# Expert stage: producing the scatter row indices on GpSimd instead of VectorE, with the store loop reordered around it

A Trainium2 kernel in raw Bass, reviewed for correctness before it was run.

## The reference

~~~python
import numpy as np
import jax
import jax.numpy as jnp
def _softmax(x, axis=-1):
    return jax.nn.softmax(x, axis=axis)
def _gelu(x):
    return jax.nn.gelu(x, approximate=True)
def _silu(x):
    return jax.nn.silu(x)
def _sigmoid(x):
    return jax.nn.sigmoid(x)
def _layernorm(x, axis=-1, eps=1e-05):
    m = jnp.mean(x, axis=axis, keepdims=True)
    v = jnp.var(x, axis=axis, keepdims=True)
    return (x - m) / jnp.sqrt(v + eps)
def _scatter_add(tgt, idx, src, axis=0):
    return tgt.at[idx].add(src)
def _segment_sum(src, seg, n):
    return jax.ops.segment_sum(src, seg, n)
kernel_name = 'mk_decoder_postln_d1_seqx_r4_ecc4c3'
def setup_inputs(seed: int=0):
    np.random.seed(seed)
    _w = jnp.asarray
    def _rec_inputs():
        import jax
        import jax.numpy as jnp
        _rk = jax.random.key(seed)
        x = -0.0003929 + 0.9999 * jax.random.normal(jax.random.fold_in(_rk, 1), (32, 256, 256), jnp.float32)
        _lenS = 256 - jax.random.randint(jax.random.fold_in(_rk, 7), (32,), 0, max(1, 256 // 4) + 1, jnp.int32)
        _lenS2 = 120 - jax.random.randint(jax.random.fold_in(_rk, 8), (32,), 0, max(1, 120 // 4) + 1, jnp.int32)
        _ctx_1024P = jax.random.normal(jax.random.fold_in(_rk, 11), (32, 16, 256), jnp.float32)
        _ctx_1024c = jax.random.dirichlet(jax.random.fold_in(_rk, 511), 0.3 * jnp.ones((16,), jnp.float32), (32, 120))
        _ctx_1024t = jnp.einsum('bsk,bkd->bsd', _ctx_1024c, _ctx_1024P)
        _ctx_1024t = _ctx_1024t * jax.lax.rsqrt(jnp.mean(jnp.square(_ctx_1024t)) + 1e-12) * 0.953939
        ctx_1024 = 2.81802e-05 + 1.00001 * (_ctx_1024t + 0.3 * jax.random.normal(jax.random.fold_in(_rk, 611), (32, 120, 256), jnp.float32))
        fside_1xSxS2_0 = 0.000675642 + 1.00031 * jax.random.normal(jax.random.fold_in(_rk, 12), (1, 256, 120), jnp.float32)
        return (x, ctx_1024, fside_1xSxS2_0)
    x, ctx_1024, fside_1xSxS2_0 = _rec_inputs()
    def _L0_attn_setup():
        import jax, jax.numpy as jnp
        import numpy as np
        DIM_IN, DIM_K, DIM_V, NH = (256, 256, 256, 16)
        DK, DV = (DIM_K // NH, DIM_V // NH)
        key = jax.random.key(seed)
        kx, kq, kk, kv = jax.random.split(key, 4)
        x = jax.random.normal(kx, (4, 512, DIM_IN), dtype=jnp.float32)
        Wq = jax.random.normal(kq, (DIM_K, DIM_IN), dtype=jnp.float32) / np.sqrt(DIM_IN)
        Wk = jax.random.normal(kk, (DK, DIM_IN), dtype=jnp.float32) / np.sqrt(DIM_IN)
        Wv = jax.random.normal(kv, (DV, DIM_IN), dtype=jnp.float32) / np.sqrt(DIM_IN)
        return {'x': x, 'Wq': Wq, 'Wk': Wk, 'Wv': Wv}
    _L0_attn_all = _L0_attn_setup()
    _L0_attn_in = {k: v for k, v in _L0_attn_all.items() if k in ('Wq', 'Wk', 'Wv')}
    del _L0_attn_all
    def _L0_xattn_setup():
        import jax, jax.numpy as jnp
        import numpy as np
        import math
        D = 256
        B, S = (8, 512)
        def _proj(x, W1, b1, W2, b2):
            h = jnp.einsum('bsd,od->bso', x, W1) + b1
            return jnp.einsum('bsd,od->bso', h, W2) + b2
        key = jax.random.key(seed)
        ks = jax.random.split(key, 8)
        q = jax.random.normal(ks[0], (B, S, D), dtype=jnp.float32)
        k = jax.random.normal(ks[1], (B, S, D), dtype=jnp.float32)
        v1 = jax.random.normal(ks[2], (B, S, D), dtype=jnp.float32)
        mask = jax.random.normal(ks[3], (1, S, S), dtype=jnp.float32)
        lim = 1.0 / math.sqrt(D)
        W1 = jax.random.uniform(ks[4], (D, D), jnp.float32, -lim, lim)
        b1 = jax.random.uniform(ks[5], (D,), jnp.float32, -lim, lim)
        W2 = jax.random.uniform(ks[6], (D, D), jnp.float32, -lim, lim)
        b2 = jax.random.uniform(ks[7], (D,), jnp.float32, -lim, lim)
        return {'q': q, 'k': k, 'v1': v1, 'mask': mask, 'W1': W1, 'b1': b1, 'W2': W2, 'b2': b2}
    _L0_xattn_all = _L0_xattn_setup()
    _L0_xattn_in = {k: v for k, v in _L0_xattn_all.items() if k in ('W1', 'b1', 'W2', 'b2')}
    del _L0_xattn_all
    def _L0_ffn_setup():
        import jax, jax.numpy as jnp
        import numpy as np
        TOP_K = 2
        EPS = 1e-09
        key = jax.random.key(seed)
        ks = jax.random.split(key, 6)
        B, T, D, H, E = (4, 512, 256, 512, 8)
        x = jax.random.normal(ks[0], (B, T, D), dtype=jnp.float32)
        Wg = jax.random.normal(ks[1], (E, D), dtype=jnp.float32) * 0.02
        W1 = jax.random.normal(ks[2], (E, 2 * H, D), dtype=jnp.float32) * 0.02
        b1 = jax.random.normal(ks[3], (E, 2 * H), dtype=jnp.float32) * 0.02
        Wo = jax.random.normal(ks[4], (D, H), dtype=jnp.float32) * 0.02
        bo = jax.random.normal(ks[5], (D,), dtype=jnp.float32) * 0.02
        return {'x': x, 'Wg': Wg, 'W1': W1, 'b1': b1, 'Wo': Wo, 'bo': bo}
    _L0_ffn_all = _L0_ffn_setup()
    _L0_ffn_in = {k: v for k, v in _L0_ffn_all.items() if k in ('Wg', 'W1', 'b1', 'Wo', 'bo')}
    del _L0_ffn_all
    return {'x': x, 'ctx_1024': ctx_1024, 'fside_1xSxS2_0': fside_1xSxS2_0, 'L0_attn_Wq': _L0_attn_in['Wq'], 'L0_attn_Wk': _L0_attn_in['Wk'], 'L0_attn_Wv': _L0_attn_in['Wv'], 'L0_xattn_W1': _L0_xattn_in['W1'], 'L0_xattn_b1': _L0_xattn_in['b1'], 'L0_xattn_W2': _L0_xattn_in['W2'], 'L0_xattn_b2': _L0_xattn_in['b2'], 'L0_ffn_Wg': _L0_ffn_in['Wg'], 'L0_ffn_W1': _L0_ffn_in['W1'], 'L0_ffn_b1': _L0_ffn_in['b1'], 'L0_ffn_Wo': _L0_ffn_in['Wo'], 'L0_ffn_bo': _L0_ffn_in['bo']}
def reference(x, ctx_1024, fside_1xSxS2_0, L0_attn_Wq, L0_attn_Wk, L0_attn_Wv, L0_xattn_W1, L0_xattn_b1, L0_xattn_W2, L0_xattn_b2, L0_ffn_Wg, L0_ffn_W1, L0_ffn_b1, L0_ffn_Wo, L0_ffn_bo):
    import jax
    import jax.numpy as jnp
    def _L0_attn_ref(x, Wq, Wk, Wv):
        import jax, jax.numpy as jnp
        import numpy as np
        DIM_IN, DIM_K, DIM_V, NH = (256, 256, 256, 16)
        DK, DV = (DIM_K // NH, DIM_V // NH)
        B, S, _ = x.shape
        scale = 1.0 / np.sqrt(DK)
        q = (x @ Wq.T).reshape(B, S, NH, DK).transpose(0, 2, 1, 3)
        k = x @ Wk.T
        v = x @ Wv.T
        dist = jnp.einsum('bhqd,bkd->bhqk', q, k) * scale
        dist = jax.nn.softmax(dist, axis=-1)
        att = jnp.einsum('bhqk,bkd->bhqd', dist, v)
        return att.transpose(0, 2, 1, 3).reshape(B, S, DIM_V)
    def _L0_xattn_ref(q, k, v1, mask, W1, b1, W2, b2):
        import jax, jax.numpy as jnp
        import numpy as np
        import math
        D = 256
        B, S = (8, 512)
        def _proj(x, W1, b1, W2, b2):
            h = jnp.einsum('bsd,od->bso', x, W1) + b1
            return jnp.einsum('bsd,od->bso', h, W2) + b2
        qp = _proj(q, W1, b1, W2, b2)
        kp = _proj(k, W1, b1, W2, b2)
        scale = 1.0 / math.sqrt(qp.shape[-1])
        qk = jnp.einsum('bqd,bkd->bqk', qp, kp) * scale
        qk = qk + mask
        attn = jax.nn.softmax(qk, axis=-1)
        return jnp.einsum('bqk,bkd->bqd', attn, v1)
    def _L0_ffn_ref(x, Wg, W1, b1, Wo, bo):
        import jax, jax.numpy as jnp
        import numpy as np
        TOP_K = 2
        EPS = 1e-09
        E = Wg.shape[0]
        gate_logits = jnp.einsum('btd,ed->bte', x, Wg)
        gate_scores = jax.nn.softmax(gate_logits, axis=-1)
        topk_val, topk_idx = jax.lax.top_k(gate_scores, TOP_K)
        topk_val = topk_val / (topk_val.sum(axis=-1, keepdims=True) + EPS)
        comb = (jax.nn.one_hot(topk_idx, E, dtype=x.dtype) * topk_val[..., None]).sum(axis=-2)
        out = jnp.zeros_like(x)
        for e in range(E):
            h = jnp.einsum('btd,hd->bth', x, W1[e]) + b1[e]
            a, b = jnp.split(h, 2, axis=-1)
            g = a * jax.nn.sigmoid(b)
            eo = jnp.einsum('bth,dh->btd', g, Wo) + bo
            out = out + eo * comb[..., e:e + 1]
        return out
    x = _layernorm(x + _L0_attn_ref(x, L0_attn_Wq, L0_attn_Wk, L0_attn_Wv), axis=-1)
    x = _layernorm(x + _L0_xattn_ref(x, ctx_1024, ctx_1024, fside_1xSxS2_0, L0_xattn_W1, L0_xattn_b1, L0_xattn_W2, L0_xattn_b2), axis=-1)
    x = _layernorm(x + _L0_ffn_ref(x, L0_ffn_Wg, L0_ffn_W1, L0_ffn_b1, L0_ffn_Wo, L0_ffn_bo), axis=-1)
    return x
_drawn_inputs = setup_inputs
def setup_inputs(seed=0):
    import zlib
    import numpy as np
    out = dict(_drawn_inputs(seed))
    spreads = {}
    factors = {'L0_xattn_b1': 28.254, 'L0_xattn_b2': 24.952, 'L0_ffn_b1': 8.0, 'L0_ffn_bo': 2.713}
    for name, (base, spread) in spreads.items():
        noise = np.random.default_rng([zlib.crc32(name.encode()), seed]).standard_normal(out[name].shape)
        drawn = base * np.exp(spread * noise) if base else spread * noise
        out[name] = jnp.asarray(drawn.astype(out[name].dtype))
    for name, factor in factors.items():
        out[name] = (out[name] * factor).astype(out[name].dtype)
    return out
~~~

## The kernel before

This version passed the check below.

Parts that the change does not touch are left out, as marked.

~~~python
from contextlib import ExitStack
import numpy as np
import concourse.bass as bass
from concourse import mybir
F32 = mybir.dt.float32
BF16 = mybir.dt.bfloat16
F32R = mybir.dt.float32r
U32 = mybir.dt.uint32
ALU = mybir.AluOpType
ACT = mybir.ActivationFunctionType
AX = mybir.AxisListType
P = 128
EPS = 1e-5
GATE_EPS = 1e-9
QPART = (0, 1, 0, 1, 0, 2)
KROWS = 96
MROWS = 3
class Step:
    def __init__(self, j, r):
        self.j, self.r = j, r
    def back(self, k):
        return Step(self.j, self.r - k)
    @property
    def fixed(self):
        return isinstance(self.j, int)
    @property
# ... lines 27 to 43 left out
def attention(nc, ctx, io, dram):
    B, S, D = io["x"].shape
    SC = io["context"].shape[1]
    NH = 16
    DK = D // NH
    DC = D // P
    QC = S // P
    E = io["wg_t"].shape[1]
    UNITS = 16
    SELF_SCALE = DK ** -0.5
    CROSS_SCALE = D ** -0.5
    GROUP = 4 * SC
    NGROUP = B // 4
    STRIDE = dram["stride"]
    def sb(name, shape, dt=F32):
        return ctx.enter_context(nc.sbuf_tensor(name, shape, dt))
    def ps(name, shape, dt=F32):
        return ctx.enter_context(nc.psum_tensor(name, shape, dt))
    def sem(name):
        return dram["semaphores"].enter_context(nc.semaphore(name))
    base, ident, neg_half, neg_one, eps_c = (dram[k] for k in ("base", "ident", "neg_half", "neg_one", "eps_c"))
    ROW = D + E + 1
# ... lines 66 to 78 left out
    ZROWS = 4
    with nc.sbuf_tensor("pad", [P, 2 * E, ROW], F32) as pad, nc.sbuf_tensor("zeros", [P, dram["g_rows"].shape[1]], F32) as zeros:
# ... lines 81 to 83 left out
    with (nc.sbuf_tensor("w1", [P, DC, D], F32) as w1, nc.sbuf_tensor("w2t", [P, DC, D], F32) as w2t,
          nc.sbuf_tensor("wc", [P, DC, D], F32) as wc, nc.sbuf_tensor("gram", [P, DC, D], F32) as gram,
          nc.sbuf_tensor("ctx_t", [P, DC, 2, GROUP], F32) as ctx_t):
        pass
    PT = 8
# ... lines 89 to 172 left out
    def wait(eng, name, value):
        if isinstance(value, int) and value <= 0:
            return
        eng.wait_ge(sm[name], value)
    def done(b, per=1, k=None):
        k = per if k is None else k
        return per * b.n + k
# ... lines 180 to 293 left out
    def gpsimd(pool):
# ... lines 295 to 317 left out
        def expert_constants():
# ... lines 319 to 334 left out
            pool.dma_start(dram["lists"][E * STRIDE:E * STRIDE + E * P, :].rearrange("(k p) r -> p k r", p=P),
                           pad[:, E:, :]).then_inc(dram["pads_stored"], 16)
        def rstd(b, var, mv, vare, nmean, out, shift, ready, more=None):
            wait(pool, var, done(b))
            if more:
# ... lines 340 to 349 left out
        def dispatch(b, c):
            for k in range(2):
                pool.indirect_dma_start(
                    out=dram["lists"], out_offset=bass.IndirectOffsetOnAxis(
                        ap=slots[:, b.s2, 2 * c + k:2 * c + k + 1], axis=0),
                    in_=x2[:, b.s2, c, :], in_offset=None).then_inc(sm[f"dispatched{b.s2}"], 16)
        def step(t):
            b7, b6, b4 = t.back(7), t.back(6), t.back(4)
# ... lines 358 to 376 left out
            if active(b4):
                wait(pool, "att_normed", done(b4, 2))
                wait(pool, f"xres_loaded{b4.s2}", 16 * b4.half + 16)
                pool.tensor_tensor(y1[:, b4.s2], att[:, b4.s2], xres[:, b4.s2], ALU.add).then_inc(sm["y1_ready"], 1)
            if active(b7):
                dispatch(b7, 1)
# ... lines 383 to 396 left out
    def tensor(pe):
# ... lines 398 to 479 left out
        def step(t):
            b1, b2, b3, b4, b5, b6 = (t.back(k) for k in range(1, 7))
            for u in range(UNITS):
# ... lines 483 to 559 left out
                if u == 15 and active(b6):
                    wait(pe, "hot_ready", done(b6))
                    bank_read(bank_b, t, "counted")
                    h0, h1 = hotsum[:, b6.s2, 0, :], hotsum[:, b6.s2, 1, :]
                    mm(psB[:, 0:E], before[:, :], h0, start=True, stop=True)
                    mm(psB[:, E:2 * E], before[:, :], h1, start=True, stop=False)
                    mm(psB[:, E:2 * E], all_ones[:, :], h0, start=False, stop=True)
                    mm(psB[:, 2 * E:3 * E], all_ones[:, :], h0, start=True, stop=False)
# ... lines 568 to 580 left out
                if active(b3):
# ... lines 582 to 588 left out
                    if u % 4 == 1 and u > 4:
                        pv(b3, u // 4 - 1)
            if t.fixed and t.n == 0:
                fold_projections()
            for g in context_group(t, UNITS):
                map_contexts(g)
            if t.fixed and t.n == 2:
                wait(pe, "keymap_copied", 2 * NGROUP)
            if t.n == B + 5:
                keep_busy(80)
        pipeline(pe, step)
    def scalar(act):
        copy = nc.scalar.copy
        act.wait_ge(sm["consts_made"], 1)
        def round_w1(e):
            act.wait_ge(dram["w1_loaded"][e], 16)
            if e == 4:
                act.wait_ge(dram["rows_cleared"], 16 * (dram["g_rows"].shape[0] // (P * ZROWS)))
                act.wait_ge(dram["pads_stored"], 32)
            if e == 0:
# ... lines 609 to 640 left out
        def step(t):
            b2, b3, b4, b5, b6 = (t.back(k) for k in range(2, 7))
            for u in range(UNITS):
                for g in context_group(t, u):
                    copy_keymap(g)
                if u == 0 and active(b5) and not draining(t.back(1)):
                    wait(act, "y2_ready", done(b5.back(2)))
                    wait(act, "x1_transposed", done(b5.back(2)))
                    norm(x1, rstd1, shift1, y1, b5, "rstd1_ready", "x1_ready")
                if u == 2 and active(b4):
                    copy_att(b4, 1)
                if u == 2 and active(b5) and not draining(t):
                    wait(act, "x1_transposed", done(b5))
                    wait(act, "cross_scored", done(b5.back(2)))
                    copy(x1t[:, b5.s2].rearrange("p c s -> p (c s)"), psA[:, :]).then_inc(sm["x1t_copied"], 1)
                if u == 3 and active(t):
                    wait(act, "q_projected", done(t))
                    wait(act, "q_stored", done(t.back(2), 16))
                    copy(qpart[:, t.s2, 0].rearrange("p c s -> p (c s)"), psB[:, :]).then_inc(sm["q1_cast"], 1)
                if u == 4 and active(b6) and not draining(t):
                    wait(act, f"x2_stored{b6.s2}", 16 * b6.half)
                    wait(act, "x2_transposed", done(b6.back(2)))
                    wait(act, f"dispatched{b6.s2}", 2 * QC * 16 * b6.half)
                    norm(x2, rstd2, shift2, y2, b6, "rstd2_ready", "x2_ready")
                if u == 6 and active(b6) and not draining(t):
                    wait(act, "x2_transposed", done(b6))
                    wait(act, "gate_scored", done(b6.back(2)))
# ... lines 668 to 712 left out
                for e in rounds.get((t.n, u), ()):
                    round_w1(e)
            if t.fixed and t.n == 0:
                copy_projections()
            for g in context_group(t, UNITS):
                copy_keymap(g)
        pipeline(act, step)
    def vector(dve):
# ... lines 721 to 725 left out
        def copy_vectors():
            dve.wait_ge(sm["setup_loaded"], 16 * 6)
            dve.wait_ge(sm["c_product"], 1)
            v.tensor_tensor(cvec[:, :], psT[:, 0, 0:DC], b2c[:, :], ALU.add).then_inc(sm["wc_copied"], 1)
            dve.wait_ge(sm["wc_copied"], 2)
            v.tensor_copy(cvec_all[:, :, :], cvec[:, :].unsqueeze(2).to_broadcast([P, DC, P])
# ... lines 732 to 738 left out
        def copy_keybias(g):
            dve.wait_ge(sm["keymap_product"], g + 1)
            v.tensor_scalar(keybias[:, g * GROUP:(g + 1) * GROUP], psT[:, 0, 0:GROUP], c_dot_c[:, :], CROSS_SCALE,
                            ALU.add, ALU.mult
                            ).then_inc(sm["bias_copied"], 1)
        def stats(y, out, b, name):
# ... lines 745 to 764 left out
        def split_max(b, k):
# ... lines 766 to 772 left out
            if k == 1:
                v.tensor_tensor(r, m, part[:, 0], ALU.subtract).then_inc(sm["m_link"], 1)
            elif k == 2:
                v.tensor_copy(part[:, 1], r).then_inc(sm["m_link"], 1)
            else:
                v.tensor_tensor(part[:, 2], r, part[:, 1], ALU.subtract).then_inc(sm["m_split"], 1)
        def own_rstd(b, mv, vare, out, shift, var, ready, k):
            if k == 0:
                wait(dve, var, done(b))
                v.tensor_scalar(vare[:, b.s2], mv[:, b.s2, :, 1], EPS, None, ALU.add).then_inc(sm[ready], 1)
            else:
                wait(dve, ready, 3 * b.n + 2)
                v.scalar_tensor_tensor(shift[:, b.s2], mv[:, b.s2, :, 0], -1.0, out[:, b.s2], ALU.mult, ALU.mult
                                       ).then_inc(sm[ready], 1)
        def own_norm(x, rs, shift, y, b, ready, name):
            wait(dve, ready, done(b, 3))
            for c in range(QC):
                last = v.tensor_scalar(x[:, b.s2, c, 0:D], y[:, b.s2, c, :], rs[:, b.s2, c:c + 1], shift[:, b.s2, c:c + 1],
                                       ALU.mult, ALU.add)
            last.then_inc(sm[name], 1)
        def drain_slot(t, u):
# ... lines 794 to 832 left out
        def step(t):
# ... lines 834 to 836 left out
            for u in range(UNITS):
# ... lines 838 to 841 left out
                if u == 9 and active(b6):
                    wait(dve, "gate_max", done(b6))
                if u == 13 and active(b4) and not draining(t):
                    wait(dve, "stats1_ready", done(b4))
                if active(b1):
# ... lines 847 to 861 left out
                if u == 1 and active(b7):
                    wait(dve, "slot_link", 3 * b7.n + 2)
                    v.tensor_reduce(slotf[:, b7.s2], chosen[:, b7.s2], AX.X, ALU.add).then_inc(sm["slot_link"], 1)
                if 1 <= u <= 4 and active(b2):
                    split_max(b2, u - 1)
# ... lines 867 to 878 left out
                if u == 4 and active(b5):
# ... lines 880 to 882 left out
                    v.scalar_tensor_tensor(cscore[:, b5.s2], psA[:, 0:QC * SC].rearrange("p (c k) -> p c k", c=QC),
                                           CROSS_SCALE, mask_b[:, b5.s2], ALU.mult, ALU.add).then_inc(sm["score_link"], 1)
                if u == 5 and active(b5):
                    wait(dve, "score_link", done(b5))
                    v.tensor_reduce(cnegmax[:, b5.s2], cscore[:, b5.s2], AX.X, ALU.max, negate=True
                                    ).then_inc(sm["cross_masked"], 1)
                if u == 7 and active(b6):
                    wait(dve, "gate_scored", done(b6))
                    wait(dve, "gate_exp", done(b6.back(2)))
                    v.tensor_copy(logits[:, b6.s2], psB[:, 0:QC * E].rearrange("p (c e) -> p c e", c=QC)
                                  ).then_inc(sm["gate_link"], 1)
                if u == 8 and active(b4) and not draining(t):
                    att_reciprocal(b4, 0)
                if u == 8 and active(b6):
# ... lines 897 to 900 left out
                    last.then_inc(sm["gate_max"], 1)
                if u == 8 and active(b4) and not draining(t):
                    att_norm(b4, 0)
                if u == 9 and active(b6):
                    for c in range(QC):
                        last = v.max_index(topi[:, b6.s2, c, :], top[:, b6.s2, c, :], logits[:, b6.s2, c, :])
                    last.then_inc(sm["gate_link"], 1)
                if u == 10 and active(b4) and not draining(t):
                    att_reciprocal(b4, 1)
                if u == 10 and active(b6):
                    gate(2)
                    v.tensor_copy(topf[:, b6.s2], topi[:, b6.s2, :, 0:2]).then_inc(sm["gate_link"], 1)
                if u == 10 and active(b4) and not draining(t):
                    att_norm(b4, 1)
                if u == 10 and active(b6):
# ... lines 916 to 919 left out
                if u == 11 and active(b6):
                    gate(4)
                    wait(dve, "counted", done(b6.back(2)))
                    v.tensor_tensor(hotsum[:, b6.s2], hot[:, b6.s2, :, 0, :], hot[:, b6.s2, :, 1, :], ALU.add
                                    ).then_inc(sm["hot_ready"], 1)
                if u == 12 and active(t):
                    wait(dve, "kv_cast", done(t))
                    wait(dve, "k_split", done(t.back(2)))
                    v.tensor_tensor(krest[0:KROWS, t.s2], psB[0:KROWS, 0:S], kstack[0:KROWS, t.s4], ALU.subtract
                                    ).then_inc(sm["k_rest"], 1)
                if u == 12 and active(b4) and not draining(t):
                    wait(dve, "y1_ready", done(b4))
                    stats(y1, stats1, b4, "stats1_ready")
                if u == 12 and active(b6):
                    wait(dve, "gate_exp", done(b6))
                    v.scalar_tensor_tensor(gden[:, b6.s2], gsum[:, b6.s2], GATE_EPS, gtop[:, b6.s2, :, 0], ALU.mult,
                                           ALU.add).then_inc(sm["gate_link"], 1)
                if u == 13 and active(b4) and not draining(t):
                    moments(stats1, mv1, b4, "var1_ready")
                if u == 13 and active(b6):
                    gate(5)
                    v.tensor_tensor(gden[:, b6.s2], gden[:, b6.s2], gtop[:, b6.s2, :, 1], ALU.add
                                    ).then_inc(sm["gate_link"], 1)
                if u == 14 and active(t):
# ... lines 944 to 952 left out
                if u == 14 and active(b5):
                    wait(dve, "crec_ready", done(b5))
                    wait(dve, "cross_out", done(b5))
                    for c in range(QC):
                        last = v.scalar_tensor_tensor(y2[:, b5.s2, c, :], psA[:, c * D:(c + 1) * D],
                                                      crec[:, b5.s2, c:c + 1], x1[:, b5.s2, c, :], ALU.mult, ALU.add)
                    last.then_inc(sm["y2_ready"], 1)
                for _ in range(splits.get((t.n, u), 0)):
                    split_w1(v, dve, dram, halved)
                    halved += 1
            if t.fixed and t.n == 0:
                copy_vectors()
            for g in context_group(t, UNITS):
                copy_keybias(g)
            if active(b6):
# ... lines 968 to 972 left out
                last.then_inc(sm["comb_ready"], 1)
                if not b6.fixed or b6.n >= 2:
                    v.tensor_scalar(x2[:, b6.s2, :, D + E], x2[:, b6.s2, :, D + E], float(2 * S), None, ALU.add)
                wait(dve, "counted", done(b6))
                wait(dve, "slot_link", 3 * b6.n - 2)
                count = psB[:, 0:3 * E].rearrange("p (c e) -> p c e", e=E)
                now, then = base[:, b6.s2, :], base[:, 1 - b6.s2, :]
                v.tensor_tensor(place[:, b6.s2], count[:, 0:QC, :], now.unsqueeze(1).to_broadcast([P, QC, E]), ALU.add)
                v.tensor_tensor(then, count[:, QC, :], now, ALU.add).then_inc(sm["slot_link"], 1)
        pipeline(dve, step)
        return halved
    return {"sync": sync, "drained": drained, "gpsimd": gpsimd, "tensor": tensor, "scalar": scalar, "vector": vector}
def experts(nc, ctx, io, dram):
    base, ident, neg_half, neg_one, eps_c = (dram[k] for k in ("base", "ident", "neg_half", "neg_one", "eps_c"))
    number, listbase, upper = dram["number"], dram["listbase"], dram["upper"]
    T = dram["sum"].shape[0]
    D = io["x"].shape[2]
    E, _, H2 = io["f1_t"].shape
    H = H2 // 2
    DC, HC = D // P, H // P
    ROW = dram["lists"].shape[1]
    ID = D + E
    STRIDE = dram["stride"]
    TILES = 2 * T // P + E - 1
    QC = 2
    PAIRS = T // (QC * P)
    def sb(name, shape, dt=F32):
        return ctx.enter_context(nc.sbuf_tensor(name, shape, dt))
    def ps(name, shape, dt=F32):
        return ctx.enter_context(nc.psum_tensor(name, shape, dt))
# ... lines 1003 to 1007 left out
    with nc.sbuf_tensor("wo_raw", [P, HC, D], F32) as wo_raw:
# ... lines 1009 to 1012 left out
    ntile = sb("ntile", [P, E])
    below = sb("below", [P, E, E])
    upto = sb("upto", [P, E])
    skip = sb("skip", [P, E])
    with (nc.sbuf_tensor("gt_hi", [P, 2, HC * P], F32R) as gt_hi, nc.sbuf_tensor("gt_lo", [P, 2, HC * P], F32R) as gt_lo):
        pass
    past = sb("past", [P, TILES, E])
    past_skip = sb("past_skip", [P, TILES, E])
    rowf = sb("rowf", [P, TILES])
    expf = sb("expf", [P, TILES])
    row_tab = sb("row_tab", [P, TILES], I32)
    exp_tab = sb("exp_tab", [P, TILES], I32)
    turn = sb("turn", [P, TILES])
    turn_tab = sb("turn_tab", [P, TILES], I32)
    pad_tab = sb("pad_tab", [P, E], I32)
    xe = sb("xe", [P, 4, ROW])
    hb = sb("hb", [P, 2, H])
    sig = sb("sig", [P, 2, H])
    xet_hi = sb("xet_hi", [P, 2, DC * P], F32R)
    xet_lo = sb("xet_lo", [P, 2, DC * P], F32R)
    slot = sb("slot", [P, 4], U32)
    csum = sb("csum2", [P, 2, QC])
    stats = sb("stats3", [P, 4, QC, 6])
    mv = sb("mv3", [P, 4, QC, 2])
    vare = sb("vare3", [P, 4, QC])
    rstd = sb("rstd3", [P, 4, QC])
    nmean = sb("nmean3", [P, 4, QC])
    shift = sb("shift3", [P, 4, QC])
    psX = ps("psX", [P, 2, 512])
    psHa = ps("psHa", [P, 2, 512])
    psHb = ps("psHb", [P, 2, 512])
    psG = psHa
    psY = psHb
    names = ["pads_written", "table_link", "tables_ready", "turns_ready", "pads_placed",
             "xe_loaded0", "xe_loaded1", "xe_loaded2", "xe_loaded3",
             "x_transposed", "b_product", "a_product",
             "xet_rounded", "xet_split", "sig_ready",
             "hb_ready", "ha_ready", "g_ready", "g_stored0", "g_stored1", "g_stored2", "g_stored3",
             "rows_loaded0", "rows_loaded1", "rows_loaded2", "rows_loaded3",
             "x2_loaded0", "x2_loaded1", "x2_loaded2", "x2_loaded3",
             "g_transposed", "gt_rounded", "gt_split", "y_product", "csum_ready", "x2_biased", "y_ready",
             "stats3_ready", "var3_ready", "rstd3_ready", "normed",
             "result_stored0", "result_stored1", "result_stored2", "result_stored3"]
    sm = {n: dram["semaphores"].enter_context(nc.semaphore(n)) for n in names}
    def wait(eng, name, value):
        if isinstance(value, int) and value <= 0:
            return
        eng.wait_ge(sm[name], value)
    def done(i, per=1):
        return per * (i.n + 1)
    def ring(i):
        return 16 * (i.j + i.r // 4)
    def active(i, count=TILES):
        return not i.fixed or 0 <= i.n < count
    def pipeline(eng, step):
        for r in range(8):
            step(Step(0, r))
        with eng.Fori(2, TILES // 4) as j:
            for r in range(4):
                step(Step(j, r))
        for r in range(TILES % 4 + 3):
            step(Step(TILES // 4, r))
    def pair_pipeline(eng, step):
        for r in range(8):
            step(Step(0, r))
        with eng.Fori(2, PAIRS // 4) as j:
            for r in range(4):
                step(Step(j, r))
        for r in range(4):
            step(Step(PAIRS // 4, r))
    stored_rows = dram["g_rows"][0:T, :].rearrange("(b p c) h -> b p c h", p=P, c=QC)
    x2_rows = dram["sum"].rearrange("(b p c) d -> b p c d", p=P, c=QC)
    out = dram["out"].rearrange("b s d -> (b s) d").rearrange("(b p c) d -> b p c d", p=P, c=QC)
    def copy_pads(eng, lists):
        eng.wait_ge(dram["pads_stored"], 32)
        eng.wait_ge(sm["pads_placed"], 1)
        for e in lists:
            row = eng.value_load(pad_tab[0:1, e:e + 1], min_val=0, max_val=(E - 1) * STRIDE + T)
            eng.dma_start(dram["lists"][bass.ds(row, P), :], dram["pad_rows"][e * P:(e + 1) * P, :]
                          ).then_inc(sm["pads_written"], 16)
    def sync(sp, drained):
        copy_pads(sp, range(0, E // 2))
        drained(sp)
        sp.wait_ge(sm["tables_ready"], 2)
        sp.wait_ge(sm["pads_written"], 16 * E)
        def step(t):
            if active(t):
                wait(sp, "g_ready", done(t.back(4)))
                row = sp.value_load(row_tab[0:1, bass.ds(t.n, 1)], min_val=0, max_val=E * STRIDE + (E - 1) * P)
                sp.dma_start(xe[:, t.s4], dram["lists"][bass.ds(row, P), :]).then_inc(sm[f"xe_loaded{t.s4}"], 16)
        pipeline(sp, step)
        sp.wait_ge(sm["a_product"], TILES)
        def load_x2(t):
            wait(sp, "y_ready", done(t.back(4), QC))
            sp.dma_start(x2in[:, t.s4], x2_rows[bass.ds(t.n, 1)].rearrange("o p c d -> (o p) c d")
                         ).then_inc(sm[f"x2_loaded{t.s4}"], 16)
        def load_rows(t):
            wait(sp, "g_transposed", done(t.back(4), QC))
            sp.dma_start(rows[:, t.s4], stored_rows[bass.ds(t.n, 1)].rearrange("o p c h -> (o p) c h")
                         ).then_inc(sm[f"rows_loaded{t.s4}"], 16)
        for n in range(4):
            load_x2(Step(0, n))
        for s in range(4):
            sp.wait_ge(sm[f"g_stored{s}"], 16 * ((TILES - s + 3) // 4))
        def pair_step(t):
            if active(t, PAIRS):
                load_rows(t)
                if not t.fixed or t.n >= 4:
                    load_x2(t)
        pair_pipeline(sp, pair_step)
    def gpsimd(pool):
        def step(t):
            o = t.back(2)
            if not active(o):
                return
            turn = None
            for m in range(1, 4):
                before = o.back(m)
                if not o.fixed or o.n >= 8:
                    turn = pool.value_load(turn_tab[0:1, bass.ds(o.n, 1)], min_val=0, max_val=16) if turn is None else turn
                    wait(pool, f"g_stored{before.s4}", ring(before) + turn)
                elif before.n >= 0:
                    wait(pool, f"g_stored{before.s4}", ring(before) + 16)
            wait(pool, "g_ready", done(o))
            pool.indirect_dma_start(out=dram["g_rows"], out_offset=bass.IndirectOffsetOnAxis(
                ap=slot[:, o.s4:o.s4 + 1], axis=0), in_=g[:, o.s4], in_offset=None, compute_op=ALU.add
                ).then_inc(sm[f"g_stored{o.s4}"], 16)
        pool.wait_ge(dram["rows_cleared"], 16 * (dram["g_rows"].shape[0] // (P * 4)))
        pool.wait_ge(sm["turns_ready"], 1)
        pipeline(pool, step)
        def pair_step(t):
            b = t.back(3)
            if active(b, PAIRS):
                wait(pool, "var3_ready", done(b))
                wait(pool, "normed", done(b.back(4)))
                pool.tensor_tensor(vare[:, b.s4], mv[:, b.s4, :, 1], eps_c[:, :], ALU.add)
                pool.tensor_tensor(nmean[:, b.s4], mv[:, b.s4, :, 0], neg_one[:, :], ALU.mult
                                   ).then_inc(sm["rstd3_ready"], 1)
                wait(pool, "rstd3_ready", 3 * b.n + 1)
                pool.tensor_tensor(rstd[:, b.s4], vare[:, b.s4], neg_half[:, :], ALU.pow).then_inc(sm["rstd3_ready"], 1)
                wait(pool, "rstd3_ready", 3 * b.n + 2)
                pool.tensor_tensor(shift[:, b.s4], nmean[:, b.s4], rstd[:, b.s4], ALU.mult
                                   ).then_inc(sm["rstd3_ready"], 1)
        pair_pipeline(pool, pair_step)
    def tensor(pe):
        mm = nc.tensor.matmul
        pe.wait_ge(sm["tables_ready"], 2)
        pe.wait_ge(dram["w1_split"], E)
        def product(out, hi, lo, w_hi, w_lo, chunks, lo_ready):
            for k in range(chunks):
                part = slice(k * P, (k + 1) * P)
                mm(out, hi[:, part], w_hi(k), start=k == 0, stop=False)
                mm(out, hi[:, part], w_lo(k), start=False, stop=False)
            lo_ready()
            for k in range(chunks):
                last = mm(out, lo[:, k * P:(k + 1) * P], w_hi(k), start=False, stop=k == chunks - 1)
            return last
        def expert(w, e, first):
            return lambda k: w[:, bass.ds(e * (DC * H2) + (k * H2 + first), H)]
        def load_expert(i):
            return pe.value_load(exp_tab[0:1, bass.ds(i.n, 1)], min_val=0, max_val=E - 1)
        ahead = []
        def step(t):
# ... lines 1176 to 1178 left out
            if active(t):
                wait(pe, f"xe_loaded{t.s4}", ring(t) + 16)
                wait(pe, "xet_split", done(t.back(2)))
                for k in range(DC):
                    last = nc.tensor.transpose(psX[:, t.s2, k * P:(k + 1) * P], xe[:, t.s4, k * P:(k + 1) * P],
                                               ident[:, :])
                last.then_inc(sm["x_transposed"], 1)
            if active(i):
                wait(pe, "xet_rounded", done(i))
                wait(pe, "hb_ready", done(i.back(2)))
                product(psHb[:, i.s2, :], xet_hi[:, i.s2], xet_lo[:, i.s2], expert(w1_hi, e, H), expert(w1_lo, e, H), DC,
                        lambda: wait(pe, "xet_split", done(i))).then_inc(sm["b_product"], 1)
                wait(pe, "ha_ready", done(i.back(2)))
                product(psHa[:, i.s2, :], xet_hi[:, i.s2], xet_lo[:, i.s2], expert(w1_hi, e, 0), expert(w1_lo, e, 0), DC,
                        lambda: None).then_inc(sm["a_product"], 1)
            if active(i) and active(t) and t.r % 4 != 3:
                ahead.append(load_expert(t))
# ... lines 1196 to 1203 left out
        def pair_step(t):
            b = t.back(1)
            for c in range(QC):
                if active(t, PAIRS):
                    if c == 0:
                        wait(pe, f"rows_loaded{t.s4}", ring(t) + 16)
                    wait(pe, "gt_split", QC * t.n + c - 1)
                    for k in range(HC):
# ... lines 1212 to 1219 left out
    def scalar(act):
# ... lines 1221 to 1224 left out
        def step(t):
            if active(t):
                wait(act, "x_transposed", done(t))
                wait(act, "a_product", done(t.back(2)))
                copy(xet_hi[:, t.s2], psX[:, t.s2, 0:D]).then_inc(sm["xet_rounded"], 1)
            i = t.back(1)
            if active(i):
                wait(act, "hb_ready", done(i))
                wait(act, "g_ready", done(i.back(2)))
                nc.scalar.activation(sig[:, i.s2], hb[:, i.s2], ACT.Sigmoid).then_inc(sm["sig_ready"], 1)
        pipeline(act, step)
        def pair_step(t):
# ... lines 1237 to 1242 left out
            if active(b, PAIRS):
                wait(act, "rstd3_ready", 3 * b.n + 3)
                wait(act, f"result_stored{b.s4}", ring(b))
                for c in range(QC):
                    last = nc.scalar.activation(result[:, b.s4, c, :], y[:, b.s4, c, :], ACT.Identity,
                                                scale=rstd[:, b.s4, c:c + 1], bias=shift[:, b.s4, c:c + 1])
                last.then_inc(sm["normed"], 1)
                wait(act, "normed", done(b))
                act.dma_start(out[bass.ds(b.n, 1)].rearrange("o p c d -> (o p) c d"), result[:, b.s4]
                              ).then_inc(sm[f"result_stored{b.s4}"], 16)
        pair_pipeline(act, pair_step)
        for s in range(4):
            act.wait_ge(sm[f"result_stored{s}"], 16 * (PAIRS // 4))
    def vector(dve, halved):
# ... lines 1257 to 1265 left out
        link(v.tensor_tensor(cnt[:, :], last, listbase[:, :], ALU.subtract))
        link(v.tensor_scalar(cnti[:, :], cnt[:, :], float(P - 1), None, ALU.add))
        link(v.tensor_single_scalar(cnti[:, :], cnti[:, :], 7, ALU.logical_shift_right))
        link(v.tensor_copy(ntile[:, :], cnti[:, :]))
        link(v.tensor_tensor(below[:, :, :], upper[:, :, :], ntile[:, :].unsqueeze(1).to_broadcast([P, E, E]), ALU.mult))
        v.tensor_scalar(skip[:, :], ntile[:, :], -float(P), float(STRIDE), ALU.mult, ALU.add)
        link(v.tensor_reduce(upto[:, :], below[:, :, :], AX.X, ALU.add))
        link(v.tensor_tensor(past[:, :, :], number[:, :].unsqueeze(2).to_broadcast([P, TILES, E]),
                             upto[:, :].unsqueeze(1).to_broadcast([P, TILES, E]), ALU.is_ge))
        link(v.tensor_tensor(past_skip[:, :, :], past[:, :, :], skip[:, :].unsqueeze(1).to_broadcast([P, TILES, E]),
                             ALU.mult))
        link(v.tensor_reduce(rowf[:, :], past_skip[:, :, :], AX.X, ALU.add))
        link(v.scalar_tensor_tensor(rowf[:, :], number[:, :], float(P), rowf[:, :], ALU.mult, ALU.add))
        v.tensor_scalar(row_tab[:, :], rowf[:, :], float(E * STRIDE + (E - 1) * P), None, ALU.min).then_inc(sm["tables_ready"], 1)
        link(v.tensor_reduce(expf[:, :], past[:, :, :], AX.X, ALU.add))
        v.tensor_scalar(exp_tab[:, :], expf[:, :], float(E - 1), None, ALU.min).then_inc(sm["tables_ready"], 1)
        link(v.tensor_tensor(turn[:, 1:TILES], expf[:, 1:TILES], expf[:, 0:TILES - 1], ALU.not_equal))
        v.tensor_scalar(turn_tab[:, 1:TILES], turn[:, 1:TILES], 16.0, None, ALU.mult).then_inc(sm["turns_ready"], 1)
        for nth in range(halved, E):
            split_w1(v, dve, dram, nth)
        dve.wait_ge(dram["wo_rounded"], 1)
        v.tensor_tensor(wo_lo[:, :, :], wo_raw[:, :, :], wo_hi[:, :, :].bitcast(F32), ALU.subtract
                        ).then_inc(dram["wo_split"], 1)
        dve.wait_ge(sm["tables_ready"], 2)
        dve.wait_ge(dram["w1_split"], E)
        dve.wait_ge(dram["wo_split"], 1)
        dve.wait_ge(dram["biases_loaded"], 16 * (1 + E))
        def step(t):
            x, i = t, t.back(1)
            if active(x):
                wait(dve, "xet_rounded", done(x))
                v.tensor_tensor(xet_lo[:, x.s2], psX[:, x.s2, 0:D], xet_hi[:, x.s2].bitcast(F32), ALU.subtract
                                ).then_inc(sm["xet_split"], 1)
            if active(i):
                e = dve.value_load(exp_tab[0:1, bass.ds(i.n, 1)], min_val=0, max_val=E - 1)
                wait(dve, "b_product", done(i))
                wait(dve, "sig_ready", done(i.back(2)))
                v.tensor_tensor(hb[:, i.s2], psHb[:, i.s2, :], b1[:, bass.ds(e * H2 + H, H)], ALU.add
                                ).then_inc(sm["hb_ready"], 1)
                wait(dve, f"xe_loaded{i.s4}", ring(i) + 16)
                wait(dve, f"g_stored{i.s4}", ring(i))
                v.tensor_copy(slot[:, i.s4:i.s4 + 1], xe[:, i.s4, ID:ID + 1])
                wait(dve, "a_product", done(i))
                v.tensor_tensor(g[:, i.s4], psHa[:, i.s2, :], b1[:, bass.ds(e * H2, H)], ALU.add
                                ).then_inc(sm["ha_ready"], 1)
                wait(dve, "ha_ready", done(i))
                wait(dve, "sig_ready", done(i))
                v.scalar_tensor_tensor(g[:, i.s4], g[:, i.s4], xe[:, i.s4, bass.ds(e + D, 1)], sig[:, i.s2], ALU.mult,
                                       ALU.mult).then_inc(sm["g_ready"], 1)
        pipeline(dve, step)
        def split_rows(t, c):
            wait(dve, "gt_rounded", QC * t.n + c + 1)
            v.tensor_tensor(gt_lo[:, c], psG[:, c], gt_hi[:, c].bitcast(F32), ALU.subtract
                            ).then_inc(sm["gt_split"], 1)
        def finish(b, c):
            wait(dve, "y_product", QC * b.n + c + 1)
            if c == 0:
                wait(dve, "normed", done(b.back(4)))
                wait(dve, "x2_biased", done(b))
            v.tensor_tensor(y[:, b.s4, c, :], psY[:, c, 0:D], x2in[:, b.s4, c, 0:D], ALU.add).then_inc(sm["y_ready"], 1)
        def pair_step(t):
            b, q = t.back(1), t.back(2)
            if active(t, PAIRS):
                wait(dve, f"x2_loaded{t.s4}", ring(t) + 16)
                v.tensor_reduce(csum[:, t.s2], x2in[:, t.s4, :, D:D + E], AX.X, ALU.add).then_inc(sm["csum_ready"], 1)
                split_rows(t, 0)
            if active(b, PAIRS):
                finish(b, 1)
            if active(q, PAIRS):
                wait(dve, "stats3_ready", done(q))
            if active(t, PAIRS):
                wait(dve, "csum_ready", done(t))
                for c in range(QC):
                    last = v.scalar_tensor_tensor(x2in[:, t.s4, c, 0:D], bo[:, :], csum[:, t.s2, c:c + 1],
                                                  x2in[:, t.s4, c, 0:D], ALU.mult, ALU.add)
                last.then_inc(sm["x2_biased"], 1)
            if active(q, PAIRS):
                for c in range(QC):
# ... lines 1344 to 1355 left out
def decoder_layer(nc, io, out):
    B, S, D = io["x"].shape
    E = io["wg_t"].shape[1]
    H2 = io["f1_b"].shape[1]
    T = B * S
    stride = T + P
    with ExitStack() as ctx:
        dram = {
            "q": nc.dram_tensor("q_parts", (2, 3, D, S), BF16, kind="Internal").ap(),
            "sum": nc.dram_tensor("sums", (T, D + E), F32, kind="Internal").ap(),
            "g_rows": nc.dram_tensor("g_rows", (T + 2 * E * P, H2 // 2), F32, kind="Internal").ap(),
            "lists": nc.dram_tensor("lists", (E * (stride + P), D + E + 1), F32, kind="Internal").ap(),
            "pad_rows": nc.dram_tensor("pad_rows", (E * P, D + E + 1), F32, kind="Internal").ap(),
# ... lines 1369 to 1375 left out
        for name, shape in (("base", [P, 2, E]), ("ident", [P, P]), ("neg_half", [P, QC]), ("neg_one", [P, QC]),
                            ("eps_c", [P, QC]), ("number", [P, 2 * T // P + E - 1]), ("listbase", [P, E]), ("upper", [P, E, E])):
            dram[name] = ctx.enter_context(nc.sbuf_tensor(name, shape, F32))
        for name in ("biases_loaded", "w1_rounded", "w1_split", "wo_loaded", "wo_rounded", "wo_split", "pads_stored", "zeros_made", "rows_cleared"):
            dram[name] = ctx.enter_context(nc.semaphore(name))
        dram["w1_loaded"] = [ctx.enter_context(nc.semaphore(f"w1_loaded{e}")) for e in range(E)]
        with ExitStack() as late:
            def place(name, shape, dt=F32):
                dram[name] = late.enter_context(nc.sbuf_tensor(name, shape, dt))
            place("b1", [P, E * H2])
            place("bo", [P, D])
            with nc.sbuf_tensor("result", [P, 4, QC, D], F32) as result:
                dram["result"] = result
            place("w1_hi", [P, W1], F32R)
            with nc.sbuf_tensor("w1_raw", [P, W1], F32) as w1_raw:
                dram["w1_raw"] = w1_raw
            with (nc.sbuf_tensor("rows", [P, 4, QC, H], F32) as rows,
                  nc.sbuf_tensor("x2in", [P, 4, QC, D + E], F32) as x2in, nc.sbuf_tensor("y", [P, 4, QC, D], F32) as y):
# ... lines 1394 to 1419 left out
def kernel(**inputs):
# ... lines 1421 to 1423 left out
    D = a["x"].shape[2]
# ... lines 1425 to 1445 left out
    for name, array in laid.items():
        array = np.ascontiguousarray(array)
        arrays[f"in_{name}"] = array
        io[name] = nc.dram_tensor(f"in_{name}", array.shape, mybir.dt.from_np(array.dtype), kind="ExternalInput").ap()
    out = nc.dram_tensor("out", a["x"].shape, F32, kind="ExternalOutput").ap()
# ... lines 1451 to 1454 left out
~~~

## The change

The expert loop on VectorE is relieved of one small instruction per tile: the cast of the row number in `xe[:, t.s4, ID:ID + 1]` to the unsigned index in `slot`. GpSimd, which issues the scatter that uses the index, now makes it two tiles ahead and announces it on a new semaphore, `slot_ready`. The scatter of tile `o` waits for both `g_ready` and `slot_ready`. The last two tiles use full waits on earlier stores instead of the looked-up `turn` value.

~~~diff
--- before.py
+++ after.py
@@ -1045,9 +1045,9 @@
     psY = psHb
     names = ["pads_written", "table_link", "tables_ready", "turns_ready", "pads_placed",
              "xe_loaded0", "xe_loaded1", "xe_loaded2", "xe_loaded3",
              "x_transposed", "b_product", "a_product",
-             "xet_rounded", "xet_split", "sig_ready",
+             "xet_rounded", "xet_split", "sig_ready", "slot_ready",
              "hb_ready", "ha_ready", "g_ready", "g_stored0", "g_stored1", "g_stored2", "g_stored3",
              "rows_loaded0", "rows_loaded1", "rows_loaded2", "rows_loaded3",
              "x2_loaded0", "x2_loaded1", "x2_loaded2", "x2_loaded3",
              "g_transposed", "gt_rounded", "gt_split", "y_product", "csum_ready", "x2_biased", "y_ready",
@@ -1122,22 +1122,27 @@
         pair_pipeline(sp, pair_step)
     def gpsimd(pool):
         def step(t):
             o = t.back(2)
-            if not active(o):
-                return
             turn = None
             for m in range(1, 4):
                 before = o.back(m)
-                if not o.fixed or o.n >= 8:
+                if active(o) and (not o.fixed or 8 <= o.n < TILES - 2):
                     turn = pool.value_load(turn_tab[0:1, bass.ds(o.n, 1)], min_val=0, max_val=16) if turn is None else turn
                     wait(pool, f"g_stored{before.s4}", ring(before) + turn)
-                elif before.n >= 0:
+                elif active(o) and before.n >= 0:
                     wait(pool, f"g_stored{before.s4}", ring(before) + 16)
-            wait(pool, "g_ready", done(o))
-            pool.indirect_dma_start(out=dram["g_rows"], out_offset=bass.IndirectOffsetOnAxis(
-                ap=slot[:, o.s4:o.s4 + 1], axis=0), in_=g[:, o.s4], in_offset=None, compute_op=ALU.add
-                ).then_inc(sm[f"g_stored{o.s4}"], 16)
+            if active(o):
+                wait(pool, "g_ready", done(o))
+                wait(pool, "slot_ready", done(o))
+            if active(t):
+                wait(pool, f"xe_loaded{t.s4}", ring(t) + 16)
+                wait(pool, f"g_stored{t.s4}", ring(t))
+                pool.tensor_copy(slot[:, t.s4:t.s4 + 1], xe[:, t.s4, ID:ID + 1]).then_inc(sm["slot_ready"], 1)
+            if active(o):
+                pool.indirect_dma_start(out=dram["g_rows"], out_offset=bass.IndirectOffsetOnAxis(
+                    ap=slot[:, o.s4:o.s4 + 1], axis=0), in_=g[:, o.s4], in_offset=None, compute_op=ALU.add
+                    ).then_inc(sm[f"g_stored{o.s4}"], 16)
         pool.wait_ge(dram["rows_cleared"], 16 * (dram["g_rows"].shape[0] // (P * 4)))
         pool.wait_ge(sm["turns_ready"], 1)
         pipeline(pool, step)
         def pair_step(t):
@@ -1303,9 +1308,8 @@
                 v.tensor_tensor(hb[:, i.s2], psHb[:, i.s2, :], b1[:, bass.ds(e * H2 + H, H)], ALU.add
                                 ).then_inc(sm["hb_ready"], 1)
                 wait(dve, f"xe_loaded{i.s4}", ring(i) + 16)
                 wait(dve, f"g_stored{i.s4}", ring(i))
-                v.tensor_copy(slot[:, i.s4:i.s4 + 1], xe[:, i.s4, ID:ID + 1])
                 wait(dve, "a_product", done(i))
                 v.tensor_tensor(g[:, i.s4], psHa[:, i.s2, :], b1[:, bass.ds(e * H2, H)], ALU.add
                                 ).then_inc(sm["ha_ready"], 1)
                 wait(dve, "ha_ready", done(i))
~~~

## The check

The check is the build for the chip, then a run in the instruction-level simulator with its race detector on. The run must end, and the outputs must be finite and agree with the reference within bounds. The ways it can end:

A. it passes
B. a data race: two accesses to the same memory (SBUF, PSUM or DRAM) that nothing orders, a PSUM bank conflict among them
C. a semaphore race: a wait that different increments can meet, or an increment or clear that is not ordered with a wait and can change what the wait sees
D. deadlock or hang: instructions wait on each other for ever, whether the build finds the cycle, the simulator stops, or the run times out
E. NaN or inf turns up in an output or on the way
F. wrong values: finite, but they differ from the reference by more than the check allows
G. a read of memory that was never written or still holds another tile's data, or an access out of bounds
H. the build refuses the kernel: no space, an operand or instruction that the hardware rules do not allow, or a check of the builder such as low-precision accumulation
I. the chip stops the program with an error

## The review, before the run

Sizes: T = 32·256 = 8192 and E = 8, so TILES = 135. The pipeline runs n = 0..7, then j = 2..32 (n = 8..131), then n = 132..137. Pool copies slot t at step t and scatters tile o = t−2.

**`slot`.** The writer is now Pool and the reader is Pool's indirect DMA.
- Before scatter o, `wait(pool, "slot_ready", done(o))` covers the copy made two steps earlier.
- Before the slot is reused, `wait(pool, f"g_stored{t.s4}", ring(t))` waits for the scatter of t−4, which was issued at step t−2. This is safe.

**`g`.** VectorE keeps `wait(dve, f"g_stored{i.s4}", ring(i))` before rewriting it, and Pool keeps `g_ready` before the scatter. This is safe.

**`xe`.** This buffer deserves the least trust, because it has a new reader. It is a ring of four that SP refills.
- SP's only wait in that loop is `wait(sp, "g_ready", done(t.back(4)))`, followed by the load into `xe[:, t.s4]`.
- Before the change, the index copy ran on VectorE ahead of the instruction that increments `g_ready`. That wait therefore covered every reader: PE through `a_product`, and VectorE itself.
- Now Pool reads `xe[:, t.s4, ID:ID + 1]`, and nothing in the VectorE path to `g_ready` waits for that read. No engine except Pool waits on `slot_ready`.

With numbers: SP's load of tile 4 overwrites `xe[:, 0]` once `g_ready` ≥ 1. VectorE reaches `g_ready` = 1 using `xe_loaded0`, the products and the sigmoid. Its `g_stored0` wait has value 0 and is skipped. Pool's copy of slot 0 needs `rows_cleared`, `turns_ready` and `xe_loaded0`, and gives SP nothing back.

The steady state has one indirect chain. `g_ready(i)` follows the completed scatter i−4, issued at Pool step i−2 after the copy of slot i−2. The load of tile i+4 is thus ordered after copy i−2, but it overwrites the row that copy i reads. The chain falls two tiles short.

In typical timing Pool copies i soon after `g_ready(i−2)`, so values would usually be right. The order is still missing, and a slow scatter wait on Pool can let SP pass it. A detector that follows semaphores should report the SP write against the Pool read. A missing `slot_ready` wait in SP's `step` explains it.

**Semaphore counts.** `slot_ready` rises once per tile to 135, from one engine in order, and is waited at o+1 ≤ t, so it is met. Pool's `xe_loaded` wait of `ring(t) + 16` counts correctly. The increment from load t+4 is unordered with that wait, for the same reason as the data. It cannot satisfy the wait early, since SP issues it only after VectorE saw load t complete.

**Deadlock.** Copy t needs load t, which needs `g_ready(t−4)`, which needs scatter t−8, issued at step t−6. Scatter o needs g(o), which needs scatter o−4. Every dependency points backwards. At the tail, o = 133 and 134 run at n = 135 and 136 with t inactive, and wait for stores already issued. At n = 137, o = 135 is inactive.

**Accumulating scatters.** For o = 130..132 the `turn` path is kept. For 133 and 134 the waits are stricter, so no ordering of `g_rows` is lost.

**Build and numerics.** GpSimd touches only SBUF here, so the Trainium skill's rule in "GPSIMD Engine Reference" against PSUM access is respected. The fp32 row numbers are small integers, exact in the cast. One extra semaphore is unlikely to exceed the 256 on the core, of which some are reserved.

**Aliasing.** `gt_hi`/`gt_lo` take 8192 bytes per partition, laid under `past` and `past_skip` (8640 bytes), so they do not reach `xe` or `slot`. Pool's first write to `slot` follows `xe_loaded0`, which follows SP's `drained(sp)`.

Chances: A 8%, B 80%, C 6%, D 1%, E 0.5%, F 2%, G 1%, H 1%, I 0.5%.

Forecast: B

## The result

The version failed with a data race.

~~~text
RaceCondition: Single-core race (core 0)
WRITE(xe) without proper synchronization with prior op READ(xe) which is Pool instruction #519, but this WRITE is only synchronized with Pool instructions through #510. The current op is SDMA packets on HWDGE queue of SP (qSPDynamicHW) engines 0,1,2,3,4,5,6,7,8,9,10,11,12,13,14,15 (#446 on engine 0).
Prior Instruction I-2399 :  PL TensorCopy wait:S[xe_loaded0]>=16 out=[dt.uint32@slot_set:[[4, 128], [1, 1]]] in=[dt.float32@xe_set+264:[[1060, 128], [1, 1]]]  update:S[slot_ready]++1
Current Instruction I-927 :  SP DMACopy out=[dt.float32@xe_set:[[1060, 128], [1, 265]], R64[SP_bcreg0_lo:SP_bcreg0_hi]] in=[dt.float32@lists_set:R[SP_tmp_925][[265, 128], [1, 265]], R64[SP_bcreg0_lo:SP_bcreg0_hi]] queue=qSPDynamicHW mode=Copy oob_is_err=True cce_op=AluOpType.bypass single_packet=False ant_dge_precooked=True  update:S[xe_loaded0]+=16
~~~

## The repair

A later version passed the same check. Against the failing version:

~~~diff
--- before.py
+++ after.py
@@ -1024,35 +1024,37 @@
     exp_tab = sb("exp_tab", [P, TILES], I32)
     turn = sb("turn", [P, TILES])
     turn_tab = sb("turn_tab", [P, TILES], I32)
     pad_tab = sb("pad_tab", [P, E], I32)
     xe = sb("xe", [P, 4, ROW])
     hb = sb("hb", [P, 2, H])
     sig = sb("sig", [P, 2, H])
     xet_hi = sb("xet_hi", [P, 2, DC * P], F32R)
     xet_lo = sb("xet_lo", [P, 2, DC * P], F32R)
+    place = sb("place2", [P, 4])
+    zero = sb("zero", [P, 1])
     slot = sb("slot", [P, 4], U32)
     csum = sb("csum2", [P, 2, QC])
     stats = sb("stats3", [P, 4, QC, 6])
     mv = sb("mv3", [P, 4, QC, 2])
     vare = sb("vare3", [P, 4, QC])
     rstd = sb("rstd3", [P, 4, QC])
     nmean = sb("nmean3", [P, 4, QC])
     shift = sb("shift3", [P, 4, QC])
     psX = ps("psX", [P, 2, 512])
     psHa = ps("psHa", [P, 2, 512])
     psHb = ps("psHb", [P, 2, 512])
     psG = psHa
     psY = psHb
-    names = ["pads_written", "table_link", "tables_ready", "turns_ready", "pads_placed",
+    names = ["pads_written", "table_link", "tables_ready", "turns_ready", "zero_ready", "pads_placed",
              "xe_loaded0", "xe_loaded1", "xe_loaded2", "xe_loaded3",
              "x_transposed", "b_product", "a_product",
-             "xet_rounded", "xet_split", "sig_ready", "slot_ready",
+             "xet_rounded", "xet_split", "sig_ready", "place_ready",
              "hb_ready", "ha_ready", "g_ready", "g_stored0", "g_stored1", "g_stored2", "g_stored3",
              "rows_loaded0", "rows_loaded1", "rows_loaded2", "rows_loaded3",
              "x2_loaded0", "x2_loaded1", "x2_loaded2", "x2_loaded3",
              "g_transposed", "gt_rounded", "gt_split", "y_product", "csum_ready", "x2_biased", "y_ready",
              "stats3_ready", "var3_ready", "rstd3_ready", "normed",
              "result_stored0", "result_stored1", "result_stored2", "result_stored3"]
     sm = {n: dram["semaphores"].enter_context(nc.semaphore(n)) for n in names}
     def wait(eng, name, value):
         if isinstance(value, int) and value <= 0:
@@ -1127,29 +1129,30 @@
             for m in range(1, 4):
                 before = o.back(m)
                 if active(o) and (not o.fixed or 8 <= o.n < TILES - 2):
                     turn = pool.value_load(turn_tab[0:1, bass.ds(o.n, 1)], min_val=0, max_val=16) if turn is None else turn
                     wait(pool, f"g_stored{before.s4}", ring(before) + turn)
                 elif active(o) and before.n >= 0:
                     wait(pool, f"g_stored{before.s4}", ring(before) + 16)
             if active(o):
                 wait(pool, "g_ready", done(o))
-                wait(pool, "slot_ready", done(o))
             if active(t):
                 wait(pool, f"xe_loaded{t.s4}", ring(t) + 16)
-                wait(pool, f"g_stored{t.s4}", ring(t))
-                pool.tensor_copy(slot[:, t.s4:t.s4 + 1], xe[:, t.s4, ID:ID + 1]).then_inc(sm["slot_ready"], 1)
+                pool.tensor_tensor(place[:, t.s4:t.s4 + 1], xe[:, t.s4, ID:ID + 1], zero[:, :], ALU.add
+                                   ).then_inc(sm["place_ready"], 1)
             if active(o):
                 pool.indirect_dma_start(out=dram["g_rows"], out_offset=bass.IndirectOffsetOnAxis(
                     ap=slot[:, o.s4:o.s4 + 1], axis=0), in_=g[:, o.s4], in_offset=None, compute_op=ALU.add
                     ).then_inc(sm[f"g_stored{o.s4}"], 16)
         pool.wait_ge(dram["rows_cleared"], 16 * (dram["g_rows"].shape[0] // (P * 4)))
         pool.wait_ge(sm["turns_ready"], 1)
+        pool.memset(zero[:, :], 0.0).then_inc(sm["zero_ready"], 1)
+        pool.wait_ge(sm["zero_ready"], 1)
         pipeline(pool, step)
         def pair_step(t):
             b = t.back(3)
             if active(b, PAIRS):
                 wait(pool, "var3_ready", done(b))
                 wait(pool, "normed", done(b.back(4)))
                 pool.tensor_tensor(vare[:, b.s4], mv[:, b.s4, :, 1], eps_c[:, :], ALU.add)
                 pool.tensor_tensor(nmean[:, b.s4], mv[:, b.s4, :, 0], neg_one[:, :], ALU.mult
                                    ).then_inc(sm["rstd3_ready"], 1)
@@ -1301,20 +1304,21 @@
                 wait(dve, "xet_rounded", done(x))
                 v.tensor_tensor(xet_lo[:, x.s2], psX[:, x.s2, 0:D], xet_hi[:, x.s2].bitcast(F32), ALU.subtract
                                 ).then_inc(sm["xet_split"], 1)
             if active(i):
                 e = dve.value_load(exp_tab[0:1, bass.ds(i.n, 1)], min_val=0, max_val=E - 1)
                 wait(dve, "b_product", done(i))
                 wait(dve, "sig_ready", done(i.back(2)))
                 v.tensor_tensor(hb[:, i.s2], psHb[:, i.s2, :], b1[:, bass.ds(e * H2 + H, H)], ALU.add
                                 ).then_inc(sm["hb_ready"], 1)
-                wait(dve, f"xe_loaded{i.s4}", ring(i) + 16)
+                wait(dve, "place_ready", done(i))
                 wait(dve, f"g_stored{i.s4}", ring(i))
+                v.tensor_copy(slot[:, i.s4:i.s4 + 1], place[:, i.s4:i.s4 + 1])
                 wait(dve, "a_product", done(i))
                 v.tensor_tensor(g[:, i.s4], psHa[:, i.s2, :], b1[:, bass.ds(e * H2, H)], ALU.add
                                 ).then_inc(sm["ha_ready"], 1)
                 wait(dve, "ha_ready", done(i))
                 wait(dve, "sig_ready", done(i))
                 v.scalar_tensor_tensor(g[:, i.s4], g[:, i.s4], xe[:, i.s4, bass.ds(e + D, 1)], sig[:, i.s2], ALU.mult,
                                        ALU.mult).then_inc(sm["g_ready"], 1)
         pipeline(dve, step)
         def split_rows(t, c):
~~~

## Which parts matter

Each of these was run through the same check:

- only the part of the repair at lines 1033 to 1033 (from `slot = sb("slot", [P, 4], U32)`) of the failing version: failed with a data race, as before
- the repair without its part at lines 1147 to 1147 (from `pipeline(pool, step)`) of the failing version: read memory that it had not written, or went out of bounds ("RuntimeError: Attempt to read data for sbuf tensor zero (id: 50) accessed memory that's uninitialized")
- the repair without its part at lines 1310 to 1312 (from `wait(dve, f"xe_loaded{i.s4}", ring(i) + 16)`) of the failing version: read memory that it had not written, or went out of bounds ("RuntimeError: Attempt to read data for sbuf tensor slot (id: 51) accessed memory that's uninitialized")

## Why

The fault is an overwrite of `xe` that nothing orders after the new Pool read.

SP refills the four-slot ring behind one wait, `wait(sp, "g_ready", done(t.back(4)))`. That wait assumes `g_ready` for a tile comes after every read of that tile's `xe` row. Before the change it did. VectorE ran `v.tensor_copy(slot[:, i.s4:i.s4 + 1], xe[:, i.s4, ID:ID + 1])` ahead of the instruction that increments `g_ready`.

The change moves the read to Pool, as `pool.tensor_copy(slot[:, t.s4:t.s4 + 1], xe[:, t.s4, ID:ID + 1])`. It announces the read on `slot_ready`, and only Pool waits on `slot_ready`. Neither VectorE's path to `g_ready` nor SP's loop learns that the copy has finished.

The message matches this:
- The prior instruction waits for `S[xe_loaded0]>=16`. The code computes `ring(t) + 16`, and 16 on slot 0 is tile 0. It reads `xe_set+264`, and ID is 256 + 8 = 264.
- The current instruction is an SP load into the start of `xe_set`, 265 elements wide, which is slot 0. The next load of that slot after tile 0 is tile 4's, and it needs only `g_ready` ≥ 1.
- VectorE reaches `g_ready` = 1 with no help from Pool's loop. Its wait on `g_stored0` has value `ring` = 0 and is skipped.
- The write is therefore synchronized with Pool only through #510, while the read is #519. The message does not show which earlier wait supplies #510.

The repair splits the job. Pool reads `xe` into a separate fp32 buffer `place` and increments `place_ready`. VectorE runs `wait(dve, "place_ready", done(i))`, casts `place` into `slot`, and only then goes on to `g_ready`. SP's unchanged wait covers the Pool read again. This is a real ordering, so it cures the race.

The other reuses hold as well:
- `place[t.s4]` is rewritten after Pool's `g_ready` wait for tile t−2, which follows VectorE's cast of tile t−4.
- `slot` is rewritten behind VectorE's own `g_stored` wait. Pool's own `g_stored{t.s4}` wait before the copy is therefore no longer needed, and its `slot_ready` wait is replaced by the `g_ready` wait, which follows VectorE's cast into `slot`.

The runs of parts separate the pieces:
- Adding only the `place2` and `zero` allocations failed with the race as before, so new space alone does nothing.
- Without the `memset` of `zero` and its wait, the run stopped on an uninitialized read of `zero`. Those lines serve the new `tensor_tensor` add and not the race.
- Without the VectorE part, the run stopped on an uninitialized read of `slot`, since nothing wrote it any more. That run shows the cast is needed. It does not isolate `wait(dve, "place_ready", done(i))`, because it failed earlier for another reason.

The reworked `turn` conditions and the bound `TILES - 2` are the same in the passing version, so they do not by themselves cause the failure.

By the code, a smaller repair would keep Pool's direct write of `slot` and add `wait(sp, "slot_ready", done(t.back(4)))` in SP's `step` before the load (not run). The evidence does not settle whether the add of zero was needed in place of a Pool copy.

## On a chip

The order is missing on a chip too. If Pool falls behind, SP's load can replace the row numbers before Pool reads them, and the scatter would then add one tile's rows at another tile's places. The Trainium skill's page "Trainium Architecture — The Big Picture" calls unsynchronized concurrent access to the same memory a real hazard; no run shown tells whether the timing on a chip would ever allow it.

## The review in hindsight

The review was right. The deciding step was to ask what SP's old wait had been covering: "nothing in the VectorE path to `g_ready` waits for that read." Its worked case, the load of tile 4 over `xe[:, 0]` behind `g_ready` ≥ 1, fits the reported pair.

One statement is looser than the code allows: "The load of tile i+4 is thus ordered after copy i−2". Scatter i−4 is issued after copy i−2, but Pool did not wait for that copy to complete. Its latest wait for the completion of a copy was `wait(pool, "slot_ready", done(o))`, which covers copies through i−4. The Trainium skill's "GPSIMD Engine Reference" says that an instruction's completion does not hold back the next Pool instruction. The proven chain therefore falls four tiles short, not two. The forecast does not depend on it, because at tile 0 there is no chain at all.

## What to carry to other kernels

When a read moves from one engine to another, find every wait that protected the old read, above all the wait of the engine that refills the buffer. A semaphore such as `g_ready` stands for all readers of a buffer only while each read is ordered to finish before its increment. A new semaphore that only the reading engine itself waits on protects that engine's later use of the result and does not by itself protect the source buffer. Work the first reuse of the ring with real counts, since waits of value 0 are skipped there and cannot lend an indirect order.
